# A change to a kernel

A Trainium2 kernel in raw Bass. Each change is traced through the code before it is run; then its result is given, and at the end why.

## The inputs

From the reference program:

~~~python
kernel_name = 'mk_cond_resid_d2_seqx_r8_66e575'
~~~

The reference program's inputs, by name, type and shape:

~~~text
x: float32 [8, 128, 512]
itok_B_0_15: int32 [8]
itok_Bx16_0_63: int32 [8, 16]
itok_B_207_1644: int32 [8]
L0_cond_weight: float32 [16, 512, 512]
L1_cond_Wq: float32 [4096, 512]
L1_cond_Wk: float32 [1024, 512]
L1_cond_Wv: float32 [1024, 512]
L1_cond_Wo: float32 [512, 4096]
L1_cond_q_norm_w: float32 [128]
L1_cond_k_norm_w: float32 [128]
L1_cond_k_cache: float32 [64, 32, 8, 128]
L1_cond_v_cache: float32 [64, 32, 8, 128]
~~~

## The kernel

This version passes the check below. Parts that the changes do not touch are left out, as marked.

~~~python
from contextlib import ExitStack
import numpy as np
import concourse.bass as bass
from concourse import mybir
F32 = mybir.dt.float32
F32R = mybir.dt.float32r
BF16 = mybir.dt.bfloat16
F16 = mybir.dt.float16
I32 = mybir.dt.int32
ALU = mybir.AluOpType
ACT = mybir.ActivationFunctionType
P = 128
NB = 8
NK = 8
G = 4
HID = 512
D = 128
NT = 4
NPG = 16
PSZ = 32
KEYS = 640
NU = NB * NK
# ... lines 23 to 38 left out
ROOT_D = float(np.sqrt(D))
T_BANK = (0, 1, 0, 0, 1)
NL = NB + 1
# ... lines 42 to 47 stand in the diff
NGRP = NPG // 4
HI_ACT = {(0, 6): (0, 1), (0, 7): (1, 0), (0, 8): (1, 1), (0, 9): (1, 1),
# ... lines 50 to 57 left out
    for hk in range(NK):
# ... lines 59 to 66 left out
def copies_of(period, act=False):
    if not 0 <= period < len(COPY_SP):
        return []
    first = sum(COPY_SP[:period]) + sum(COPY_ACT[:period]) + (COPY_SP[period] if act else 0)
    return [((k // NGRP + NL) % NB, k % NGRP)
            for k in range(first, first + (COPY_ACT if act else COPY_SP)[period])]
def build(nc, x, xt, lw, wall, kv, ids_lens, table, pages, qkw, consts, iota, out):
    with ExitStack() as ctx:
        def sb(name, shape, dt=F32):
            return ctx.enter_context(nc.sbuf_tensor(name, shape, dt))
        def pb(name, shape, dt=F32):
            return ctx.enter_context(nc.psum_tensor(name, shape, dt))
        def sem(name):
            return ctx.enter_context(nc.semaphore(name))
# ... lines 81 to 95 left out
        raw = sb("raw", [P, 4 * HID + 256])
        m1 = sb("m1", [P, G, D])
        m2 = sb("m2", [P, G, D])
        k1 = sb("k1", [P, D])
        k2 = sb("k2", [P, D])
        qh = sb("qh", [P, 2, G * P], F32R)
# ... lines 102 to 115 stand in the diff
        ssq = sb("ssq", [P, 2, 8])
# ... lines 117 to 143 left out
        lws = first[:, HID:5 * HID].rearrange("p (t n) -> p t n", t=4)
        upper = pr[:, G - G * (NA % 2):2 * G - G * (NA % 2), :].rearrange("p g k -> p (g k)")
        lws1 = upper[:, 0:2048].rearrange("p (t n) -> p t n", t=4)
        xts1 = upper[:, 2048:2560].rearrange("p (t n) -> p t n", t=4)
# ... lines 148 to 156 stand in the diff
            return a.bitcast(F16).rearrange("p (k n) -> p k n", n=P)
        ring_rest = pr[:, RING:2 * G, :].rearrange("p g k -> p (g k)")
# ... lines 159 to 164 stand in the diff
        T = pb("T", [P, 2, 512])
        O = pb("O", [P, 512])
# ... lines 167 to 172 stand in the diff
                                          slots("d_rawk", 2), slots("d_rawv", 2))
        d_lw = [slots("d_lwa", 4), slots("d_lwb", 1)]
        d_out = sem("d_out")
        d_copy = slots("d_copy", NB)
        d_k, d_v, d_mask, d_lenc, d_rows = (slots("d_k", 2), slots("d_v", 2), slots("d_mask", 2),
                                            sem("d_lenc"), sem("d_rows"))
        d_t1 = [slots("d_t1a", 2), slots("d_t1b", 2)]
        d_t2 = [slots("d_t2a", 2), slots("d_t2b", 2)]
        c_id0, c_ident, c_mhalf, c_mask_new = (sem("c_id0"), sem("c_ident"), sem("c_mhalf"),
                                               sem("c_mask_new"))
        c_ilf, c_tabf, c_kidx, c_kidx1, c_pos, c_ang, c_sin, c_cos = (
            sem("c_ilf"), sem("c_tabf"), sem("c_kidx"), sem("c_kidx1"), sem("c_pos"), sem("c_ang"), sem("c_sin"),
            sem("c_cos"))
        c_rope, c_ropep, c_ropew, c_lenc, c_rows = (sem("c_rope"), sem("c_ropep"), sem("c_ropew"),
                                                    sem("c_lenc"), sem("c_rows"))
        l_mm, l_add, l_t, l_hi, l_lo = (sem("l_mm"), sem("l_add"), sem("l_t"), sem("l_hi"),
                                        sem("l_lo"))
        w_hi, w_lo = slots("w_hi", NWC), slots("w_lo", NWC)
        p_q, p_kv, p_qt, p_kt, p_s, p_t, p_pv, p_y = (
            sem("p_q"), sem("p_kv"), sem("p_qt"), sem("p_kt"), sem("p_s"), sem("p_t"), sem("p_pv"),
            sem("p_y"))
# ... lines 194 to 207 stand in the diff
        kt_regs = [nc.sync.alloc_register(f"page{j}") for j in range(4)]
        id_reg = nc.sync.alloc_register("id")
        copy_regs = [nc.scalar.alloc_register(f"copied{j}") for j in range(12)]
        def bc(src, n):
            return src.unsqueeze(0).broadcast_to([P, n])
        def place(u):
            return (u - NA) % 2
        def slot(u, g):
            return G * place(u) + g if u < NA else (G * (u - NA) + g) % RING
        def lower16(u, g):
            part = slice(g % 2 * (KEYS // 2), (g % 2 + 1) * (KEYS // 2))
            return pr[:, slot(u, g - g % 2), part].bitcast(F16)
        def turned_at(u, t):
            if u == LAST:
# ... lines 222 to 236 stand in the diff
            if v >= 2 and t == 0:
                e.wait_ge(g_kc, v - 1)
# ... lines 239 to 248 left out
        def copy_page(e, b, k, number):
            rows = slice(2 if b >= NL - NB else 4, 2 * NK)
            e.dma_start(copy[rows, b, k, :].rearrange("r (s n) -> s r n", s=16),
                        kv[rows, bass.ds(number, 1), :].rearrange("r a (s n) -> (a s) r n", s=16)
                        ).then_inc(d_copy[b], 16)
        def load_k(e, v):
# ... lines 255 to 261 stand in the diff
        def l0_in(b):
# ... lines 263 to 291 left out
        def _(e):
# ... lines 293 to 326 left out
            def load_v(v):
# ... lines 328 to 335 stand in the diff
                if pair == 0:
                    if u == NA:
                        e.wait_ge(l_mm, NB)
# ... lines 339 to 345 stand in the diff
                    upper16[:, 2 * pair:2 * pair + 2, :].rearrange("p g k -> p (g k)")
                ).then_inc(d_t1[u % 2][pair], 16)
            def turn_lower(u, pair):
                if pair == 0:
# ... lines 350 to 356 stand in the diff
                    pr[:, slot(u, 2 * pair), :].bitcast(F16)
                ).then_inc(d_t2[u % 2][pair], 16)
# ... lines 359 to 387 left out
            for i in range(0, NA):
# ... lines 389 to 391 left out
                if i + 2 < NL:
                    for t in range(NT):
                        load_kt(e, kt_regs, i + 2, t)
                        if t == (1 if i else 0) and i + 3 < NB:
                            load_x(i + 3)
# ... lines 397 to 407 stand in the diff
                    turn_lower(i - 1, 1)
                if i + 1 < NU:
                    load_mask(i + 1)
                if i - 3 >= NU - NB:
                    store(i - 3)
                next_weights(i)
                if i == NA:
# ... lines 415 to 422 stand in the diff
            for half in range(2):
                e.wait_ge(v_y, NU + half)
# ... lines 425 to 428 left out
        def _(e):
            def gather_v(v, t):
                hk, b = divmod(v, NB)
                if t == 0:
# ... lines 433 to 443 stand in the diff
                ).then_inc(d_rawv[v % 2], 16)
            def minus(dst, src, hi):
                return e.tensor_tensor(dst, src, hi.bitcast(F32), ALU.subtract)
            def split_w(period, place):
                for hk, c in at_period(LO_POOL, period, place):
                    e.wait_ge(w_hi[c], hk + 1)
                    minus(wl[:, wl_cols(hk, c)], w_raw(hk, c), wh[:, wh_cols(hk, c)]
                          ).then_inc(w_lo[c], 1)
            def norm(u, g):
# ... lines 453 to 481 stand in the diff
                    e.wait_ge(p_s, 4 * (j - 1))
                minus(kl[:, j % 2, 0:512], rawk[raw_at(j)], kh[:, j % 2, 0:512]).then_inc(g_kc, 1)
            def q_sum(j):
                e.wait_ge(v_qm2, j + 1)
                e.tensor_tensor(m1[:, :, :], m1[:, :, :], m2[:, :, :], ALU.add).then_inc(q_added, 1)
# ... lines 487 to 503 left out
            def rope_part(n, part):
                src = sn if part < 2 else cs
                wt, scale = ((qw_s, -1.0), (kw_s, ROOT_D))[n]
                half = slice(64 * (part % 2), 64 * (part % 2) + 64)
                dst = tab[:, 2:NB, 2 * n + (part < 2), half]
                wv = wt[:, half].unsqueeze(1).broadcast_to([P, NB - 2, 64])
                e.wait_ge(c_sin if part < 2 else c_cos, 1)
                e.wait_ge(d_small, 16)
                e.tensor_tensor(dst, src[:, 2:NB, :], wv, ALU.mult).then_inc(c_ropew, 1)
                e.wait_ge(c_ropew, {0: 1, 2: 2, 3: 3}[part])
                e.tensor_scalar(dst, dst, -scale if part == 1 else scale, 1.0, ALU.mult,
                                ALU.mult).then_inc(c_ropep, 1)
            e.memset(ident[:, :], 0.0).then_inc(c_id0, 1)
            e.wait_ge(c_id0, 1)
# ... lines 518 to 523 stand in the diff
                gather_v(0, t)
            for t in range(2):
# ... lines 526 to 534 stand in the diff
                split_w(i, 0)
# ... lines 536 to 540 left out
                keys_lo(j)
# ... lines 542 to 553 stand in the diff
                split_w(i, 1)
# ... lines 555 to 560 left out
            for i in range(NA + 1, NU + 1):
                j, w = i + 1, i - 1
                nxt = j < NU
                split_w(i, 0)
# ... lines 565 to 581 stand in the diff
                return e.activation(dst, src, ACT.Copy)
            def split_chunk(hk, c):
                e.wait_ge(d_w[c], 16 * (hk + 1))
                wait_products(e, NWC * hk + c - NWH)
                rounded(wh[:, wh_cols(hk, c)], w_raw(hk, c)).then_inc(w_hi[c], 1)
            def split_w(period, place):
                for hk, c in at_period(HI_ACT, period, place):
                    split_chunk(hk, c)
            def l0_hi(b):
                e.wait_ge(l_t, b + 1)
# ... lines 592 to 625 stand in the diff
                else:
                    e.wait_ge(d_k[j % 2], 16 * ((j - NL) // 2 + 1))
                if j >= 2:
                    e.wait_ge(p_s, 4 * (j - 1))
                rounded(kh[:, j % 2, 0:512], rawk[raw_at(j)]).then_inc(a_kc, 1)
            def q_squares(j):
                e.wait_ge(v_qm2, j + 1)
                for r in range(G):
                    part = Q[:, r * D:(r + 1) * D]
                    made = e.activation(part, part, ACT.Square, accum_out=ssq[:, j % 2, r:r + 1])
                made.then_inc(a_sqq, 1)
            def k_squares(j):
# ... lines 638 to 647 stand in the diff
                    first_page = NPG * b + 4 * t
# ... lines 649 to 652 left out
                return pages_of
# ... lines 654 to 663 stand in the diff
                             scale=rc[:, u % 2, g:g + 1]).then_inc(a_f1, 1)
            def norm_last(g):
                e.wait_ge(v_rc, 2 * LAST + 1)
                e.activation(pr[:, slot(LAST, g), :], pr[:, slot(LAST, g), :], ACT.Copy,
                             scale=rc[:, LAST % 2, g:g + 1]).then_inc(a_norm, 1)
            def q_hi(j):
                e.wait_ge(p_qt, j + 1)
                if j >= 2:
                    e.wait_ge(p_s, 4 * (j - 1))
                rounded(qh[:, j % 2, :], T[:, 1, :]).then_inc(a_q, 1)
# ... lines 674 to 676 left out
            def exp(u, g):
                e.wait_ge(v_max, 4 * u + g + 1)
                e.activation(pr[:, slot(u, g), :], pr[:, slot(u, g), :], ACT.Exp,
                             bias=nb[:, u % 2, g:g + 1], scale=-1.0,
                             accum_out=sm[:, u % 2, g:g + 1]).then_inc(a_exp, 1)
# ... lines 682 to 706 left out
            for i in range(-1, NA + 1):
                j, w, o, lb = i + 1, i - 1, i - 2, i + 2
                real, turn = i >= 0, w >= 0
# ... lines 710 to 720 left out
                if turn:
                    p_hi(w, 0)
# ... lines 723 to 733 stand in the diff
                    copy_page(e, *place)
# ... lines 735 to 757 left out
                if real:
                    exp(i, 3)
                for place in copied[3 * len(copied) // 4:4 * len(copied) // 4]:
# ... lines 761 to 767 stand in the diff
                    upper_plane(w, 2)
                    upper_plane(w, 3)
                if real:
                    exp(i, 0)
                if nxt:
                    q_squares(j)
                if o == LAST:
                    last_output_hi(0)
# ... lines 776 to 784 stand in the diff
                if nxt:
                    q_hi(j)
                if i + 2 < NU:
                    load_k(e, i + 2)
                if i < LAST:
# ... lines 790 to 825 stand in the diff
                      ).then_inc(w_lo[c], 1)
            def split_w(period, place):
                for hk, c in at_period(LO_DVE, period, place):
                    split_chunk(hk, c)
            def rope_part(n, part, rest):
                src = sn if part < 2 else cs
                wt, scale = ((qw_s, -1.0), (kw_s, ROOT_D))[n]
# ... lines 833 to 894 left out
            def norm_last(g):
                e.wait_ge(v_rc, 2 * LAST + 2)
                e.tensor_scalar(pr[:, slot(LAST, g), :], pr[:, slot(LAST, g), :],
                                rc[:, LAST % 2, g:g + 1], None, ALU.mult).then_inc(v_norm, 1)
            def lower_plane(u, g):
                e.wait_ge(a_f1, G * (u - NA) + g + 1)
                if g % 2:
                    e.wait_ge(v_f2, G * (u - NA) + g)
                e.scalar_tensor_tensor(
# ... lines 904 to 921 stand in the diff
                e.tensor_tensor(acc[:, NB - 1, part], acc[:, NB - 1, part], last_y(half), ALU.add
# ... lines 923 to 939 left out
            def first_q_sum():
                e.wait_ge(v_qm2, 1)
                e.tensor_tensor(m1[:, :, :], m1[:, :, :], m2[:, :, :], ALU.add).then_inc(q_added, 1)
            def k_products(j):
                e.wait_ge(a_vn, j + 1)
# ... lines 945 to 947 left out
                    e.wait_ge(c_rope, 8)
# ... lines 949 to 959 stand in the diff
                else:
                    e.wait_ge(g_krst0, 1)
                e.wait_ge(v_km, j + 1)
                e.tensor_tensor_reduce(k1[:, :], k1[:, :], k2[:, :], rst[:, j % 2, 4:5], 3e38,
                                       ALU.add, ALU.min, kmin[:, :]).then_inc(v_kadd, 1)
            def q_lo(j):
                e.wait_ge(a_q, j + 1)
                minus(ql[:, j % 2, :], T[:, 1, :], qh[:, j % 2, :]).then_inc(v_q, 1)
# ... lines 968 to 988 left out
            for b in range(NB):
                made = e.tensor_scalar(ang[:, b, :], inv_s, posf[:, b:b + 1], None, ALU.mult)
# ... lines 991 to 1018 left out
            for i in range(-1, NA + 1):
                j, w, o, lb = i + 1, i - 1, i - 2, i + 2
                turn = w >= 0
                if i == 2:
                    key_rows_1()
                if o >= 0:
                    output_lo(o)
                if i >= 0:
                    largest(i, 0)
                if i == 0:
                    l0_lo(1)
                q_products(j)
# ... lines 1031 to 1034 left out
                if turn:
                    p_lo(w, 0)
                if i >= 0:
                    largest(i, 1)
                if turn:
# ... lines 1040 to 1046 stand in the diff
                if i == NA:
                    scaled_recip(i, 0)
# ... lines 1049 to 1056 left out
                if 0 <= i < NA:
                    recip(i, slice(0, 3))
# ... lines 1059 to 1064 stand in the diff
                if turn:
                    p_lo(w, 3)
                    p_lo(w, 4)
# ... lines 1068 to 1079 left out
                elif i == NA:
                    lower_plane(i, 1)
                    scaled_recip(i, 1)
                if o >= 0:
                    add_output(o)
            for i in range(NA + 1, NU + 2):
                j, w, o = i + 1, i - 1, i - 2
                real, nxt, turn = i < NU, j < NU, w < NU
                if real:
                    largest(i, 0)
                if w < LAST:
                    lower_plane(w, 2)
                if nxt:
# ... lines 1093 to 1103 left out
                if w == LAST:
                    for t in range(1, 5):
# ... lines 1106 to 1112 stand in the diff
                elif i == LAST:
                    recip(i, slice(0, 2))
                if real:
                    largest(i, 2)
                if nxt:
                    k_sum(j)
                if i < LAST:
                    lower_plane(i, 0)
# ... lines 1121 to 1126 stand in the diff
                split_w(i, 1)
                if i < LAST:
                    lower_plane(i, 1)
                elif i == LAST:
# ... lines 1131 to 1144 left out
        def _(e):
            def three(dst, lh, ll, rh, rl, first, last):
                e.matmul(dst, lh, rh, start=first, stop=False)
                e.matmul(dst, lh, rl, start=False, stop=False)
                return e.matmul(dst, ll, rh, start=False, stop=last)
            def four_turned(dst, tiles):
                for i, tile in enumerate(tiles):
                    made = e.transpose(dst[:, i * P:(i + 1) * P], tile, ident[:, :])
                return made
            def l0_part(b, t):
                xs, ws = l0_in(b)
# ... lines 1156 to 1162 stand in the diff
                    e.wait_ge(d_lw[b % 2][t], 16 * (b // 2 + 1))
                made = e.matmul(l0_bank(b), xs[:, t, :], ws[:, t, :], start=(t == 0), stop=(t == 3))
                if t == 3:
                    made.then_inc(l_mm, 1)
# ... lines 1167 to 1187 left out
            def project_kv(v):
# ... lines 1189 to 1194 left out
                for t in range(4):
                    hi = wh_cols(hk, 4 + t // 2).start + t % 2 * 256
                    lo = wl_cols(hk, 4 + t // 2).start + t % 2 * 256
                    made = three(KV[:, 0:256], xh[:, t, x_cols(b)], xl[:, t, x_cols(b)],
                                 wh[:, hi:hi + 256], wl[:, lo:lo + 256], t == 0, t == 3)
                made.then_inc(p_kv, 1)
            def scores(u, g):
                qs = slice(g * P, (g + 1) * P)
                def part(l, r, first, last):
                    for a in range(2):
                        made = e.matmul(S[:, a, 0:320], l[:, u % 2, qs],
# ... lines 1206 to 1210 left out
                if u or g:
                    e.wait_ge(v_max, 4 * u + g)
                part(qh, kh, True, False)
                if g == 0:
                    e.wait_ge(g_kc, u + 1)
                    e.wait_ge(v_kn, u + 1)
                part(qh, kl, False, False)
                if g == 0:
                    e.wait_ge(v_q, u + 1)
                part(ql, kh, False, True).then_inc(p_s, 1)
            def turn_p(u, t):
                if t == 0:
                    e.wait_ge(g_norm, 4 * u + 4)
                if t < 2 and u >= 1:
                    e.wait_ge(v_p, 5 * (u - 1) + 4 + t)
                elif t in (2, 3):
                    e.wait_ge(v_p, 5 * u + t if t == 3 else 5 * u + 1)
                elif t == 4:
                    e.wait_ge(v_q, u + 3)
                four_turned(T[:, T_BANK[t], :], [pr[:, slot(u, g), t * P:(t + 1) * P]
                                                 for g in range(G)]).then_inc(p_t, 1)
            def turn_last(t):
# ... lines 1233 to 1235 left out
                elif t == 1:
                    e.wait_ge(v_q, NU)
                elif t == 2:
                    e.wait_ge(v_max, 4 * NU)
                elif t == 4:
                    e.wait_ge(v_p, 5 * NA + 1)
# ... lines 1242 to 1276 stand in the diff
                    e.wait_ge(v_kn, NU)
                if r in (0, 2) and half == 0:
                    e.wait_ge(v_o, NU + r // 2)
                hi = wh_cols(NK - 1, 6 + r).start + 256 * half
                lo = wl_cols(NK - 1, 6 + r).start + 256 * half
                made = three(last_y(half), oh[:, r * P:(r + 1) * P], ol[:, r * P:(r + 1) * P],
                             wh[:, hi:hi + 256], wl[:, lo:lo + 256], r == 0, r == 3)
                if r == 3:
                    made.then_inc(p_y, 1)
# ... lines 1286 to 1321 left out
            for i in range(-1, NA + 1):
                j, w, o, lb = i + 1, i - 1, i - 2, i + 2
                turn, last = w >= 0, o >= 0
# ... lines 1325 to 1343 left out
                    scores(i, 2)
# ... lines 1345 to 1350 stand in the diff
                    for t in range(1, 4):
                        l0_part(1, t)
                elif lb == 2:
# ... lines 1354 to 1373 left out
                if turn:
                    times_v(w, 3)
                if last:
                    project_o(o, 3)
                if turn:
                    times_v(w, 4)
            for i in range(NA + 1, NU):
                j, w, o = i + 1, i - 1, i - 2
                nxt = j < NU
                scores(i, 0)
                if nxt:
# ... lines 1385 to 1389 left out
                if nxt:
                    project_kv(j)
                else:
                    scores(i, 1)
# ... lines 1394 to 1399 stand in the diff
                if nxt:
# ... lines 1401 to 1474 left out
~~~

## The check

Each version is built for the chip and then run in the instruction-level simulator with its race detector on. The run must end, and the outputs must be finite and agree with the reference within bounds. A version can fail by a data race, a semaphore race, a deadlock, NaN or inf, wrong values, a read of memory that it has not written, or a refusal by the build. The simulator fills memory that was never written with NaN and refuses most reads of bytes that still belong to an earlier tile. The race detector takes semaphore waits and drains, with what follows from them, as order. Queue order serves between TensorE's matmuls and transposes, except in the row-tile case below; on another engine it does not order a compute instruction's write after an earlier compute instruction's read, whatever the distance. It also counts as data races, when nothing orders them, two engines on one PSUM bank and 32-partition quadrant, reads included; two matmuls from different row tiles of one tiling mode into one bank and quadrant; and two Pool instructions in which different Q7 cores both read or both write the same 16 partitions, the cores being counted from each operand's start partition. A wait on an engine's compute instruction covers its earlier compute instructions. Most reads of SBUF or PSUM bytes last written under another tensor's name are refused, padding included.

## Change 1, to the kernel above

~~~diff
--- before.py
+++ after.py
@@ -42,6 +42,8 @@
 NA = 8
 LAST = NU - 1
 PS = 4096.0
+V_UP = 204.0 * 2 ** 23
+V_DOWN = 38.0 * 2 ** 23
 RING = 6
 COPY_SP = (0, 1, 1, 1, 1, 1, 1, 2, 0, 1, 1, 1, 1, 1)
 COPY_ACT = (2, 2, 3, 2, 2, 3, 3, 2, 1, 0, 0, 0, 0, 0)
@@ -102,14 +104,19 @@
         ql = sb("ql", [P, 2, G * P], F32R)
         kh = sb("kh", [P, 2, KEYS], F32R)
         kl = sb("kl", [P, 2, KEYS], F32R)
-        vh = sb("vh", [P, 2, NT, D], F32R)
-        vl = sb("vl", [P, 2, NT, D], F32R)
-        vnh = sb("vnh", [P, 3, D], F32R)
-        vnl = sb("vnl", [P, 3, D], F32R)
+        vraw = sb("vraw", [P, 3, (NT + 1) * D])
+        vh = sb("vh", [P, 2, NT + 1, D], F16)
+        vl = sb("vl", [P, 2, NT + 1, D], F16)
+        vjunk = sb("vjunk", [P, (NT + 1) * D], BF16)
+        vss = sb("vss", [P, 2], BF16)
+        vexp = sb("vexp", [P, 2], I32)
+        vsc = sb("vsc", [P, 2], I32)
+        vrc = sb("vrc", [P, 4], I32)
+        ones = sb("ones", [P, P], BF16)
         pr = sb("pr", [P, 2 * G, KEYS])
         turned = sb("turned", [P, 5, G * P], F16)
-        pth = sb("pth", [P, 3, G * P], F32R)
-        ptl = sb("ptl", [P, 3, G * P], F32R)
+        pth = sb("pth", [P, 3, G * P], F16)
+        ptl = sb("ptl", [P, 3, G * P], F16)
         oh = sb("oh", [P, G * P], F32R)
         ol = sb("ol", [P, G * P], F32R)
         ident = sb("ident", [P, P])
@@ -148,9 +155,7 @@
         spare = wraw[:, NWC * WC:NWL * WC]
         lws3 = spare[:, 0:2048].rearrange("p (t n) -> p t n", t=4)
         xts3 = spare[:, 2048:2560].rearrange("p (t n) -> p t n", t=4)
-        rawk = [raw[:, 2 * HID * n:2 * HID * n + HID] for n in range(2)]
-        rawv = [raw[:, 2 * HID * n + HID:2 * HID * (n + 1)].rearrange("p (t d) -> p t d", t=NT)
-                for n in range(2)]
+        rawk = [raw[:, HID * n:HID * n + HID] for n in range(2)]
         upper16 = raw[:, 2 * HID:2 * HID + G * KEYS // 2].bitcast(F16).rearrange(
             "p (g k) -> p g k", g=G)
         def plane(a):
@@ -159,6 +164,12 @@
         planes = ((plane(first[:, 0:5 * HID // 2]), plane(first[:, 5 * HID // 2:5 * HID])),
                   (plane(ring_rest), turned[:, :, :].rearrange("p t n -> p (t n)").rearrange(
                       "p (k n) -> p k n", n=P)))
+        def raw_v(u):
+            return vraw[:, u % 3, :].rearrange("p (t d) -> p t d", t=NT + 1)
+        def v_scale(u):
+            return vsc[:, u % 2:u % 2 + 1].bitcast(F32)
+        def v_back(u):
+            return vrc[:, u % 4:u % 4 + 1].bitcast(F32)
         def plane_tile(u, which, t):
             return planes[place(u)][which].rearrange("p (g t) n -> p g t n", g=G)[:, :, t, :]
         S = pb("S", [P, 2, 512])
@@ -167,6 +178,7 @@
         Q = pb("Q", [P, 512])
         KV = pb("KV", [P, 512])
         Y = pb("Y", [P, 512])
+        v_total_at = S[:, 0, 320:321]
         d_ids, d_small, d_tab, d_page, d_iota = (sem("d_ids"), sem("d_small"), sem("d_tab"),
                                                  sem("d_page"), sem("d_iota"))
         d_w, d_xt, d_x, d_rawk, d_rawv = (slots("d_w", NWC), slots("d_xt", 2), slots("d_x", 2),
@@ -194,14 +206,16 @@
         a_sqk, a_vn, a_sqq, a_exp, a_kc, a_kn, a_q, a_p, a_o = (
             sem("a_sqk"), sem("a_vn"), sem("a_sqq"), sem("a_exp"), sem("a_kc"), sem("a_kn"),
             sem("a_q"), sem("a_p"), sem("a_o"))
-        v_max, v_rc, v_qm1, v_qm2, v_km, v_vn, v_kadd = (
-            sem("v_max"), sem("v_rc"), sem("v_qm1"), sem("v_qm2"), sem("v_km"), sem("v_vn"),
-            sem("v_kadd"))
+        v_max, v_rc, v_qm1, v_qm2, v_km, v_kadd = (
+            sem("v_max"), sem("v_rc"), sem("v_qm1"), sem("v_qm2"), sem("v_km"), sem("v_kadd"))
         v_kn, v_q, v_p, v_o, v_y = sem("v_kn"), sem("v_q"), sem("v_p"), sem("v_o"), sem("v_y")
         g_vhi, g_vlo, g_kc, g_var, g_rst, g_norm = (
             sem("g_vhi"), sem("g_vlo"), sem("g_kc"), sem("g_var"), sem("g_rst"), sem("g_norm"))
         q_added, g_kvar0, g_krst0 = sem("q_added"), sem("g_kvar0"), sem("g_krst0")
-        v_sm, a_f1, v_f2, g_pl = sem("v_sm"), sem("a_f1"), sem("v_f2"), sem("g_pl")
+        v_sm, a_f1, v_f2 = sem("v_sm"), sem("a_f1"), sem("v_f2")
+        c_ones, a_vss, p_vt, v_exp, g_vs, g_vr, g_vm = (
+            sem("c_ones"), sem("a_vss"), sem("p_vt"), sem("v_exp"), sem("g_vs"), sem("g_vr"),
+            sem("g_vm"))
         a_norm, v_norm = sem("a_norm"), sem("v_norm")
         copy = nc.dram_tensor("cache_rows", (2 * NK, NB, NPG, PSZ * D), F32, kind="Internal").ap()
         mask_rows = nc.dram_tensor("mask_rows", (NB, NT * P), BF16, kind="Internal").ap()
@@ -222,15 +236,17 @@
                 return S[:, t - 2, :] if t in (2, 3) else T[:, t % 2, :]
             return T[:, T_BANK[t], :]
         def p_place(parts, u, t):
-            if u == LAST and t >= 3:
-                return (qh, ql)[parts][:, t - 3, :]
+            if u == LAST:
+                return planes[1][parts].rearrange("p k n -> p (k n)")[:, G * P * t:G * P * (t + 1)]
             return (pth, ptl)[parts][:, (5 * u + t) % 3, :]
+        def turned_part(u, t):
+            return 5 * (NA if u == LAST else u) + t
         def last_o(half):
             return Q[:, 0:256] if half == 0 else S[:, 0, 256:512]
         def last_y(half):
             return KV[:, 0:256] if half == 0 else O[:, 256:512]
         def raw_at(u):
-            return place(u) if u < NA else 0
+            return u % 2
         def taken(u):
             return 16 * ((u - NA) // 2 + 1)
         def load_kt(e, regs, v, t):
@@ -255,7 +271,7 @@
             hk, b = divmod(v, NB)
             if v < NL + NB:
                 e.wait_ge(d_copy[b], 16 * NPG)
-            e.wait_ge(g_kc, v - 1 if v <= NA else v)
+            e.wait_ge(g_kc, v - 1)
             e.dma_start(rawk[raw_at(v)].rearrange("d (k r) -> d k r", r=PSZ),
                         copy[2 * hk + 1, b].rearrange("k (d r) -> d k r", r=PSZ)
                         ).then_inc(d_k[v % 2], 16)
@@ -328,8 +344,8 @@
                 hk, b = divmod(v, NB)
                 if v < NL + NB:
                     e.wait_ge(d_copy[b], 16 * NPG)
-                e.wait_ge(g_vlo, v - 1 if v <= NA else v)
-                e.dma_start(rawv[raw_at(v)], copy[2 * hk, b].rearrange(
+                e.wait_ge(g_vlo, v - 2)
+                e.dma_start(raw_v(v)[:, 0:NT, :], copy[2 * hk, b].rearrange(
                     "k (r d) -> (k r) d", d=D).rearrange("(t p) d -> p t d", p=P)
                             ).then_inc(d_v[v % 2], 16)
             def turn_upper(u, pair):
@@ -339,7 +355,7 @@
                     elif u == NA + 1:
                         e.wait_ge(p_t, 5 * NA)
                     else:
-                        e.wait_ge(a_p, 5 * (u - 2) + 5)
+                        e.wait_ge(p_pv, 5 * (u - 2) + 5)
                 e.wait_ge(a_f1, G * (u - NA) + 2 * pair + 2)
                 e.dma_start_transpose(
                     planes[place(u)][0][:, 10 * pair:10 * pair + 10, :],
@@ -350,7 +366,7 @@
                     if u == NA:
                         e.wait_ge(l_mm, NB)
                     elif u >= NA + 2:
-                        e.wait_ge(g_pl, 5 * (u - 2 - NA) + 5)
+                        e.wait_ge(p_pv, 5 * (u - 2) + 5)
                 e.wait_ge(v_f2, G * (u - NA) + 2 * pair + 2)
                 e.dma_start_transpose(
                     planes[place(u)][1][:, 10 * pair:10 * pair + 10, :],
@@ -397,11 +413,7 @@
                 else:
                     load_k(e, i + 2)
                 for n, (b, t) in enumerate(copies_of(i)):
-                    if n == 2 and NL <= i + 2 < NA:
-                        load_v(i + 2)
                     copy_pages(b, t)
-                if len(copies_of(i)) <= 2 and NL <= i + 2 < NA:
-                    load_v(i + 2)
             for i in range(NA, NU + 2):
                 if NA <= i - 1 < LAST:
                     turn_upper(i - 1, 1)
@@ -415,8 +427,8 @@
                     load_k(e, i + 2)
                 for b, t in copies_of(i):
                     copy_pages(b, t)
-                if NL <= i < NU:
-                    load_v(i)
+                if NL <= i + 1 < NU:
+                    load_v(i + 1)
                 if i < LAST:
                     turn_upper(i, 0)
                     turn_lower(i, 0)
@@ -433,11 +445,11 @@
                     e.wait_ge(c_kidx, 1)
                     if hk == 1:
                         e.wait_ge(c_kidx1, 1)
-                    if v >= 2:
-                        e.wait_ge(g_vlo, v - 1)
+                    if v >= 3:
+                        e.wait_ge(g_vlo, v - 2)
                 rows_of = (kidx, kidx1)[hk]
                 e.indirect_dma_start(
-                    out=rawv[raw_at(v)][:, t, :], out_offset=None,
+                    out=raw_v(v)[:, t, :], out_offset=None,
                     in_=kv.rearrange("c a (r d) -> (c a r) d", d=D),
                     in_offset=bass.IndirectOffsetOnAxis(
                         ap=rows_of[:, NT * b + t:NT * b + t + 1], axis=0)
@@ -453,29 +465,23 @@
                 e.wait_ge(v_rc, 2 * u + (2 if g == 3 else 1))
                 e.tensor_scalar(pr[:, slot(u, g), :], pr[:, slot(u, g), :], rc[:, u % 2, g:g + 1],
                                 1.0, ALU.mult, ALU.mult).then_inc(g_norm, 1)
-            def p_lo(u, t):
-                i = 5 * u + t
-                if t == 0:
-                    for pair in range(2):
-                        e.wait_ge(d_t2[u % 2][pair], taken(u))
-                e.wait_ge(p_pv, i - 2)
-                if u == NA and t < 3:
-                    e.wait_ge(v_p, 5 * NA)
-                e.tensor_scalar(ptl[:, i % 3, :].rearrange("p (g n) -> p g n", g=G),
-                                plane_tile(u, 1, t), 1.0 / PS, 1.0, ALU.mult, ALU.mult
-                                ).then_inc(g_pl, 1)
-            def values_hi(u):
-                if u < NL:
-                    e.wait_ge(d_rawv[u % 2], 64 * (u // 2 + 1))
-                else:
-                    e.wait_ge(d_v[u % 2], 16 * ((u - NL) // 2 + 1))
+            def values(u):
+                e.wait_ge(v_exp, u + 1)
+                e.tensor_scalar(vsc[:, u % 2:u % 2 + 1], vexp[:, u % 2:u % 2 + 1], -1.0, V_UP,
+                                ALU.mult, ALU.add).then_inc(g_vs, 1)
+                e.tensor_scalar(vrc[:, u % 4:u % 4 + 1], vexp[:, u % 2:u % 2 + 1], 1.0, V_DOWN,
+                                ALU.mult, ALU.add).then_inc(g_vr, 1)
+                e.wait_ge(g_vs, u + 1)
+                e.tensor_scalar(raw_v(u), raw_v(u), v_scale(u), 1.0, ALU.mult, ALU.mult
+                                ).then_inc(g_vm, 1)
                 if u >= 2:
                     e.wait_ge(p_pv, 5 * (u - 1))
-                e.tensor_scalar(vh[:, u % 2, :, :], rawv[raw_at(u)], 1.0, 1.0, ALU.mult, ALU.mult
+                e.wait_ge(g_vm, u + 1)
+                e.tensor_scalar(vh[:, u % 2, :, :], raw_v(u), 1.0, 1.0, ALU.mult, ALU.mult
                                 ).then_inc(g_vhi, 1)
-            def values_lo(u):
                 e.wait_ge(g_vhi, u + 1)
-                minus(vl[:, u % 2, :, :], rawv[raw_at(u)], vh[:, u % 2, :, :]).then_inc(g_vlo, 1)
+                e.tensor_tensor(vl[:, u % 2, :, :], raw_v(u), vh[:, u % 2, :, :], ALU.subtract
+                                ).then_inc(g_vlo, 1)
             def keys_lo(j):
                 e.wait_ge(a_kc, j + 1)
                 if j >= 2:
@@ -518,6 +524,7 @@
             e.affine_select(out=ident[:, :], in_=ident[:, :], compare_op=ALU.not_equal, fill=1.0,
                             base=0, pattern=[[-1, P]], channel_multiplier=1).then_inc(c_ident, 1)
             e.memset(mhalf[:, :], -0.5).then_inc(c_mhalf, 1)
+            e.memset(ones[:, :], 1.0).then_inc(c_ones, 1)
             e.memset(mask[:, :, NT * P:KEYS], 0.0).then_inc(c_mask_new, 1)
             e.wait_ge(c_mhalf, 1)
             for t in range(NT):
@@ -526,9 +533,6 @@
                 gather_v(1, t)
             for i in range(-1, NA + 1):
                 j = i + 1
-                if 0 < i < NA:
-                    values_hi(i)
-                    values_lo(i)
                 if 1 < j < NL:
                     gather_v(j, 0)
                     gather_v(j, 1)
@@ -542,12 +546,11 @@
                 if i == -1:
                     gather_v(1, 2)
                     gather_v(1, 3)
-                elif i == 0:
-                    values_hi(i)
-                    values_lo(i)
                 if 1 < j < NL:
                     gather_v(j, 2)
                     gather_v(j, 3)
+                if 0 <= i < NA:
+                    values(i)
                 if 0 <= i < NA:
                     for g in range(3):
                         norm(i, g)
@@ -565,17 +568,10 @@
                 if nxt:
                     keys_lo(j)
                     q_sum(j)
-                values_hi(w)
                 if nxt:
                     scales(j)
-                values_lo(w)
-                if w < LAST:
-                    for t in range(3):
-                        p_lo(w, t)
+                values(w)
                 split_w(i, 1)
-                if w < LAST:
-                    p_lo(w, 3)
-                    p_lo(w, 4)
         @block.scalar
         def _(e):
             def rounded(dst, src):
@@ -592,34 +588,26 @@
                 rounded(xh[:, :, x_cols(b)], Q[:, :].rearrange("p (t n) -> p t n", t=4)
                         ).then_inc(l_hi, 1)
             def p_hi(u, t):
-                i = 5 * u + t
-                if u < NA:
-                    e.wait_ge(p_t, i + 1)
-                elif u == LAST:
-                    e.wait_ge(p_t, 5 * NA + t + 1)
-                elif t == 0:
-                    for pair in range(2):
-                        e.wait_ge(d_t1[u % 2][pair], taken(u))
-                if u == LAST and t >= 3:
-                    e.wait_ge(p_s, 4 * (u + t - 3))
-                elif i >= 3:
-                    e.wait_ge(p_pv, i - 2)
-                if u < NA or u == LAST:
-                    rounded(p_place(0, u, t), turned_at(u, t)).then_inc(a_p, 1)
-                else:
-                    e.activation(pth[:, i % 3, :].rearrange("p (g n) -> p g n", g=G),
-                                 plane_tile(u, 0, t), ACT.Copy, scale=1.0 / PS).then_inc(a_p, 1)
+                e.wait_ge(p_t, turned_part(u, t) + 1)
+                if u == LAST:
+                    e.wait_ge(p_pv, 5 * (LAST - 1))
+                elif 5 * u + t >= 3:
+                    e.wait_ge(p_pv, 5 * u + t - 2)
+                e.activation(p_place(0, u, t), turned_at(u, t), ACT.Copy, scale=PS).then_inc(a_p, 1)
             def output_hi(o):
                 e.wait_ge(p_pv, 5 * o + 5)
                 if o >= 1:
                     e.wait_ge(p_y, 4 * o)
-                rounded(oh[:, :], O[:, :]).then_inc(a_o, 1)
+                e.wait_ge(g_vr, o + 1)
+                e.activation(oh[:, :], O[:, :], ACT.Copy, scale=v_back(o)).then_inc(a_o, 1)
             def last_output_hi(half):
                 e.wait_ge(p_pv, 5 * LAST + 1 + half)
                 if half == 0:
                     e.wait_ge(p_y, 4 * LAST)
+                    e.wait_ge(g_vr, NU)
                 part = slice(256 * half, 256 * half + 256)
-                rounded(oh[:, part], last_o(half)).then_inc(a_o, 1)
+                e.activation(oh[:, part], last_o(half), ACT.Copy, scale=v_back(LAST)
+                             ).then_inc(a_o, 1)
             def keys_hi(j):
                 if j < NL:
                     e.wait_ge(d_rawk[j % 2], 256 * (j // 2 + 1))
@@ -638,10 +626,21 @@
                 e.wait_ge(p_kv, j + 1)
                 e.activation(KV[:, 384:512], KV[:, 0:128], ACT.Square,
                              accum_out=ssq[:, j % 2, 4:5]).then_inc(a_sqk, 1)
-            def new_v_hi(j):
+            def new_v(j):
                 if j >= 3:
-                    e.wait_ge(p_pv, 5 * (j - 2))
-                rounded(vnh[:, j % 3, :], KV[:, 128:256]).then_inc(a_vn, 1)
+                    e.wait_ge(g_vlo, j - 2)
+                rounded(raw_v(j)[:, NT, :], KV[:, 128:256]).then_inc(a_vn, 1)
+            def v_squares(u):
+                if u < NL:
+                    e.wait_ge(d_rawv[u % 2], 64 * (u // 2 + 1))
+                else:
+                    e.wait_ge(d_v[u % 2], 16 * ((u - NL) // 2 + 1))
+                if u >= 2:
+                    e.wait_ge(p_vt, u - 1)
+                e.wait_ge(a_vn, u + 1)
+                with nc.allow_low_precision(reason="picks a power of two alone"):
+                    e.activation(vjunk[:, :], vraw[:, u % 3, :], ACT.Square,
+                                 accum_out=vss[:, u % 2:u % 2 + 1]).then_inc(a_vss, 1)
             def copied_pages(period):
                 pages_of = []
                 for n, (b, t) in enumerate(copies_of(period, act=True)):
@@ -654,10 +653,7 @@
             def upper_plane(u, g):
                 n = u - NA
                 e.wait_ge(v_rc, 2 * (NA + n) + g // 2 + 1)
-                if n == 0:
-                    e.wait_ge(g_kc, NA)
-                    e.wait_ge(g_vlo, NA)
-                else:
+                if n > 0:
                     e.wait_ge(d_t1[(u - 1) % 2][g // 2], taken(u - 1))
                     e.wait_ge(v_f2, G * (n - 1) + g + 1)
                 e.activation(upper16[:, g, :], pr[:, slot(u, g), :], ACT.Copy,
@@ -723,11 +719,12 @@
                     p_hi(w, 1)
                 if i == -1:
                     k_squares(j)
-                    new_v_hi(j)
+                    new_v(j)
                 q_squares(j)
                 if i >= 0:
+                    v_squares(i)
                     k_squares(j)
-                    new_v_hi(j)
+                    new_v(j)
                 if real:
                     exp(i, 1)
                 for place in copied[1 * len(copied) // 4:2 * len(copied) // 4]:
@@ -761,7 +758,7 @@
                     copy_page(e, *place)
             for i in range(NA + 1, NU + 2):
                 j, w, o = i + 1, i - 1, i - 2
-                real, nxt, turn = i < NU, j < NU, w < NU
+                real, nxt = i < NU, j < NU
                 if nxt:
                     keys_hi(j)
                 if w < LAST:
@@ -776,9 +773,11 @@
                     last_output_hi(1)
                 elif w != LAST:
                     output_hi(o)
+                if real:
+                    v_squares(i)
                 if nxt:
                     k_squares(j)
-                    new_v_hi(j)
+                    new_v(j)
                 if real:
                     exp(i, 1)
                 split_w(i, 0)
@@ -790,36 +789,35 @@
                     upper_plane(i, 0)
                 elif i == LAST:
                     norm_last(0)
-                    p_hi(w, 0)
                     exp(i, 2)
                     norm_last(1)
-                    p_hi(w, 1)
                     exp(i, 3)
-                if turn and i != LAST:
+                if w == LAST:
                     p_hi(w, 0)
-                if w == LAST:
                     output_hi(w - 1)
-                if turn and i != LAST:
                     p_hi(w, 1)
                 if i < LAST:
                     exp(i, 2)
-                if turn:
+                if w == LAST:
                     p_hi(w, 2)
                 if nxt:
                     new_k_hi(j)
                 if i < LAST:
                     upper_plane(i, 1)
-                if turn:
+                if w == LAST:
                     p_hi(w, 3)
                 if i < LAST:
                     exp(i, 3)
                 split_w(i, 1)
-                if turn:
+                if w == LAST:
                     p_hi(w, 4)
         @block.vector
         def _(e):
             def minus(dst, src, hi):
                 return e.tensor_tensor(dst, src, hi.bitcast(F32), ALU.subtract)
+            def less_scaled(dst, src, scale, hi):
+                return e.scalar_tensor_tensor(out=dst, in0=src, scalar=scale, in1=hi.bitcast(F32),
+                                              op0=ALU.mult, op1=ALU.subtract)
             def split_chunk(hk, c):
                 e.wait_ge(w_hi[c], hk + 1)
                 minus(wl[:, wl_cols(hk, c)], w_raw(hk, c), wh[:, wh_cols(hk, c)]
@@ -904,18 +902,25 @@
                     out=lower16(u, g), in0=pr[:, slot(u, g), :], scalar=rc[:, u % 2, g:g + 1],
                     in1=upper16[:, g, :], op0=ALU.mult, op1=ALU.subtract).then_inc(v_f2, 1)
             def p_lo(u, t):
-                i = 5 * u + t
-                e.wait_ge(a_p, i + 1)
-                minus(p_place(1, u, t), turned_at(u, t), p_place(0, u, t)).then_inc(v_p, 1)
+                e.wait_ge(a_p, turned_part(u, t) + 1)
+                e.scalar_tensor_tensor(out=p_place(1, u, t), in0=turned_at(u, t), scalar=PS,
+                                       in1=p_place(0, u, t), op0=ALU.mult, op1=ALU.subtract
+                                       ).then_inc(v_p, 1)
+            def v_exponent(u):
+                e.wait_ge(p_vt, u + 1)
+                if u >= 2:
+                    e.wait_ge(g_vr, u - 1)
+                e.tensor_scalar(vexp[:, u % 2:u % 2 + 1], v_total_at.bitcast(I32), 24, 23,
+                                ALU.logical_shift_right, ALU.logical_shift_left).then_inc(v_exp, 1)
             def q_part(v, which):
                 return tab[:, v % NB, which, :].unsqueeze(1).broadcast_to([P, G, D])
             def output_lo(o):
                 e.wait_ge(a_o, o + 1)
-                minus(ol[:, :], O[:, :], oh[:, :]).then_inc(v_o, 1)
+                less_scaled(ol[:, :], O[:, :], v_back(o), oh[:, :]).then_inc(v_o, 1)
             def last_output_lo(half):
                 e.wait_ge(a_o, NU + half)
                 part = slice(256 * half, 256 * half + 256)
-                minus(ol[:, part], last_o(half), oh[:, part]).then_inc(v_o, 1)
+                less_scaled(ol[:, part], last_o(half), v_back(LAST), oh[:, part]).then_inc(v_o, 1)
             def last_add(half):
                 e.wait_ge(p_y, 4 * LAST + 1 + half)
                 part = slice(256 * half, 256 * half + 256)
@@ -949,11 +954,6 @@
                 e.tensor_tensor(k1[:, :], KV[:, 0:128], tab[:, j % NB, 2, :], ALU.mult)
                 e.tensor_tensor(halves(k2[:, :])[:, ::-1, :], halves(KV[:, 0:128]),
                                 halves(tab[:, j % NB, 3, :]), ALU.mult).then_inc(v_km, 1)
-            def new_v_lo(j):
-                e.wait_ge(a_vn, j + 1)
-                if j >= 3:
-                    e.wait_ge(p_pv, 5 * (j - 2))
-                minus(vnl[:, j % 3, :], KV[:, 128:256], vnh[:, j % 3, :]).then_inc(v_vn, 1)
             def k_sum(j):
                 if j:
                     e.wait_ge(g_rst, j + 1)
@@ -1040,7 +1040,6 @@
                     p_lo(w, 1)
                 split_w(i, 0)
                 k_products(j)
-                new_v_lo(j)
                 if i == 0:
                     for part in range(2):
                         rope_part(1, part, 1)
@@ -1059,6 +1058,7 @@
                 if 2 < lb < NB:
                     l0_add(lb)
                 if i >= 0:
+                    v_exponent(i)
                     largest(i, 3)
                 if i == NA:
                     lower_plane(i, 0)
@@ -1106,7 +1106,6 @@
                         p_lo(w, t)
                 split_w(i, 0)
                 if nxt:
-                    new_v_lo(j)
                     k_products(j)
                 if i < LAST:
                     scaled_recip(i, 0)
@@ -1121,6 +1120,7 @@
                 if nxt:
                     q_lo(j)
                 if real:
+                    v_exponent(i)
                     largest(i, 3)
                 if nxt:
                     new_k_lo(j)
@@ -1156,7 +1156,8 @@
                 if t == 0:
                     e.wait_ge(d_xt[b % 2], 16 * (b // 2 + 1))
                     if b >= 4:
-                        e.wait_ge(v_vn, b)
+                        e.wait_ge(v_km, b)
+                        e.wait_ge(a_vn, b)
                     elif b >= 1:
                         e.wait_ge(l_add, b)
                 if b == 0 or t == 0:
@@ -1242,35 +1243,40 @@
                 four_turned(turned_at(LAST, t),
                             [pr[:, slot(LAST, g), t * P:(t + 1) * P] for g in range(G)]
                             ).then_inc(p_t, 1)
+            def v_total(u):
+                if u == 0:
+                    e.wait_ge(c_ones, 1)
+                e.wait_ge(a_vss, u + 1)
+                if u >= 1:
+                    e.wait_ge(v_exp, u)
+                e.matmul(v_total_at, ones[:, :], vss[:, u % 2:u % 2 + 1], start=True, stop=True
+                         ).then_inc(p_vt, 1)
             def times_v(u, t):
-                i = 5 * u + t
                 if t == 0:
                     e.wait_ge(g_vlo, u + 1)
-                    e.wait_ge(v_vn, u + 1)
                     if u >= 1:
                         e.wait_ge(v_o, u)
+                    if u >= NA:
+                        for pair in range(2):
+                            e.wait_ge(d_t1[u % 2][pair], taken(u))
+                            e.wait_ge(d_t2[u % 2][pair], taken(u))
                 if u < NA:
-                    e.wait_ge(v_p, i + 1)
+                    e.wait_ge(v_p, 5 * u + t + 1)
+                    ph, pl = p_place(0, u, t), p_place(1, u, t)
                 else:
-                    e.wait_ge(a_p, i + 1)
-                    e.wait_ge(g_pl, i + 1 - 5 * NA)
-                hi = vh[:, u % 2, t, :] if t < NT else vnh[:, u % 3, :]
-                lo = vl[:, u % 2, t, :] if t < NT else vnl[:, u % 3, :]
-                three(O[:, :], hi, lo, pth[:, i % 3, :], ptl[:, i % 3, :], t == 0, t == 4
+                    ph, pl = plane_tile(u, 0, t), plane_tile(u, 1, t)
+                three(O[:, :], vh[:, u % 2, t, :], vl[:, u % 2, t, :], ph, pl, t == 0, t == NT
                       ).then_inc(p_pv, 1)
             def last_times_v(t, half):
                 u, part = LAST, slice(256 * half, 256 * half + 256)
                 if t == 0 and half == 0:
                     e.wait_ge(g_vlo, NU)
-                    e.wait_ge(v_vn, NU)
                     e.wait_ge(a_sqq, NU)
                 if half == 0:
-                    e.wait_ge(v_p, 5 * NA + t + 1)
-                hi = vh[:, u % 2, t, :] if t < NT else vnh[:, u % 3, :]
-                lo = vl[:, u % 2, t, :] if t < NT else vnl[:, u % 3, :]
-                made = three(last_o(half), hi, lo, p_place(0, u, t)[:, part],
-                             p_place(1, u, t)[:, part], t == 0, t == 4)
-                if t == 4:
+                    e.wait_ge(v_p, turned_part(u, t) + 1)
+                made = three(last_o(half), vh[:, u % 2, t, :], vl[:, u % 2, t, :],
+                             p_place(0, u, t)[:, part], p_place(1, u, t)[:, part], t == 0, t == NT)
+                if t == NT:
                     made.then_inc(p_pv, 1)
             def last_project(r, half):
                 if r == 0 and half == 0:
@@ -1345,6 +1351,8 @@
                 if turn:
                     turn_p(w, 2)
                 turn_q(j)
+                if i >= 0:
+                    v_total(i)
                 if lb == 1:
                     l0_part(1, 0)
                     turn_k(j)
@@ -1394,6 +1402,7 @@
                 scores(i, 2)
                 if nxt:
                     turn_q(j)
+                v_total(i)
                 for r in range(G if nxt else 2):
                     project_o(o, r)
                 scores(i, 3)
~~~

### Trace

1. The diff, hunk by hunk.
- Constants `V_UP`, `V_DOWN`.
- New tiles `vraw` (three slots), `vjunk`, `vss`, `vexp`, `vsc`, `vrc`, `ones`; `vh`, `vl`, `pth`, `ptl` become F16; `vnh`, `vnl` go.
- `rawk[n]` moves to `raw[:, 512n:512n+512]`; `rawv` goes.
- Views `raw_v`, `v_scale`, `v_back`; `v_total_at = S[:, 0, 320:321]`.
- Semaphores `v_vn`, `g_pl` go; seven arrive.
- `p_place(LAST)` moves into `planes[1]`; `turned_part`; `raw_at = u % 2`.
- Sync: `load_k` waits `g_kc >= v-1`; `load_v` waits `g_vlo >= v-2` and is issued as `load_v(i+1)`; `turn_upper`, `turn_lower` wait `p_pv`.
- Pool: `gather_v` into `vraw`; `values` replaces `values_hi`, `values_lo`, `p_lo`; memset of `ones`.
- ScalarE: `p_hi`, `output_hi` scaled; `new_v`, `v_squares`; `upper_plane` loses two waits.
- VectorE: `less_scaled`, `p_lo`, `v_exponent`; `new_v_lo` goes.
- TensorE: `l0_part` waits; `v_total`; `times_v` reads the planes directly.

2. Layout of `raw`. `rawk` covers columns 0 to 1023; `upper16` covers 1024 to 2303. They no longer overlap, so the two waits dropped from `upper_plane` guard nothing now. `load_k(10)` fills slot 0 after `g_kc >= 9`, which is `keys_lo(8)`, the last reader, itself behind `a_kc >= 9`.

3. Slots of `vraw`. `NL = 9`. Units 0 to 8 are gathered; the loop from `i = 8` issues `load_v(9)` up to `load_v(63)`, none missing. `load_v(9)` writes slot 0 after `g_vlo >= 7`, the end of `values(6)`, which follows `v_squares(6)` through `a_vss`, `p_vt`, `v_exp`. `new_v(j)` waits `g_vlo >= j-2`, the same guard. Can `load_v(11)` add to `d_v[1]` before `v_squares(9)` has passed its wait of 16? It needs `g_vlo >= 9`, the end of `values(8)`. Pool runs `values(w)` for `w = 8` at period 9, and `values(8)` by its own waits needs only `v_squares(8)`. `load_v(11)` is issued at sync period 10, after `turn_lower(9, 1)`, which waits `v_f2 >= 8`, `lower_plane(9, 3)`. That sits on VectorE in period 10, behind `v_exponent(9)`, which follows `v_squares(9)`. That chain orders it. For the gathers, `gather_v(2, 0)` has no `g_vlo` wait now and adds to `d_rawv[0]`, where `v_squares(0)` waits for 64. It is issued at the top of Pool period 1, after `values(0)` waited `v_exp >= 1`, so it follows `v_squares(0)`. Likewise `gather_v(3)` follows `values(1)`.

4. Bank `S[:, 0]`. `v_total(i)` writes column 320 on all quadrants, after `scores(i, 2)` on TensorE. VectorE reads that bank in `largest(i, 2)`. Is the write ordered after that read? `v_total` waits `a_vss >= i+1` and `v_exp >= i` only. `turn_q(j)` stands just before it and its waits are left out. Second loop, `i = 9`: `v_squares(9)` is issued between `exp(9, 0)` and `exp(9, 1)`, so `a_vss` carries only `v_max >= 37`, `largest(9, 0)`. `scores(9, 2)` waits `v_max >= 38`, `largest(9, 1)`. `largest(9, 2)` raises `v_max` to 39, and the first printed TensorE wait for 39 is in `scores(9, 3)`, issued after `v_total(9)`.

5. Could `turn_q(j)` supply the order? On VectorE the printed sequence is `largest(i, 2)`, `k_sum(j)`, then `q_lo(j)`. `q_lo(j)` follows `q_hi(j)`, which follows `turn_q(j)`. `turn_q` turns the query tiles, so its input precedes it from `q_sum(j)` on Pool; `q_sum` waits `v_qm2`, issued on VectorE ahead of `k_products` and of `largest(i, 2)`. The printed lines give no path from `largest(i, 2)` to `turn_q(j)`. The last trip needs no unseen line there: at `i = 63`, `nxt` is false, `turn_q` is skipped, and `v_total(63)` follows `scores(63, 2)` directly. Its waits are `a_vss >= 64`, which ScalarE raises before `exp(63, 1)`, and `v_exp >= 63`, which is `v_exponent(62)` of the previous period. Neither follows `largest(63, 2)`.

6. Is the order given the other way round? `largest(i, 2)` has its body left out; it consumes the scores, counted by `p_s`, which `scores(i, 2)` raises before `v_total(i)` is issued. The diff does not touch `largest`, and `p_vt` is a new semaphore waited only in `v_squares` and `v_exponent`; on VectorE `v_exponent(i)` comes after `largest(i, 2)` in the second loop. So a TensorE write to bank `S[:, 0]` and a VectorE read of scores in that bank are unordered. The columns differ, 320 against 0 to 319, but the Trainium skill, "PSUM — Partial Sum Buffer", states that two engines on one bank and quadrant collide even at different addresses, and the check counts this as a data race.

7. The read side of the total. `v_exponent(i)` waits `p_vt >= i+1` and reads column 320. `scores(i, 3)` follows `v_total(i)` and waits `v_max >= 4i+3`, `largest(i, 2)`. VectorE issues `v_exponent(i)` after `largest(i, 2)` and before `largest(i, 3)`. Hence `scores(i, 3)` may write `S[:, 0, 0:320]` as soon as `largest(i, 2)` ends, while `v_exponent(i)` reads the same bank. Nothing in `scores` waits `v_exp`; with `g = 3` its only wait is the `v_max` one. In the second loop `project_o` lies between, with waits left out; the output split it consumes precedes that point on VectorE in the first loop (`output_lo(o)` at the top). This is a second conflict on the same bank, on every unit from 0.

8. Accumulation bits. `v_total` has `start=True` and clears the bank's bits after the group of `scores(i, 2)` is complete; `scores(i, 3)` opens with `start=True`. No sum is broken.

9. `vjunk`. `v_squares(u)` overwrites it after waiting `p_vt >= u-1`, which follows `v_squares(u-2)`; the write of `u-1` is covered only if some ScalarE wait follows it. `exp(u-1, 3)` waits `v_max >= 4u`, after `v_exponent(u-1)`, which closes it.

10. `vexp`. `v_exponent(u)` waits `g_vr >= u-1`, covering both Pool reads of `values(u-2)`. Pool runs `values(8)` in period 9 while `v_exponent(9)` needs only `values(7)`; no cycle. `vrc` has four slots, and `values(u)` overwrites that of `u-4` after `v_exp >= u+1`, long after `output_lo(u-4)` on VectorE.

11. Arithmetic. With biased exponent E of the total, `vexp` holds `(E >> 1) << 23`. The scale has exponent `204 - (E >> 1)`; for E = 143 that is 133, a factor 64, keeping values below 2^15. The return exponent is `38 + 71 = 109`; the product is 2^(6-18) = 2^-12, cancelling `PS`. All are multiples of 2^23, exact in fp32.

12. Build. The bf16 accumulator is wrapped in `allow_low_precision`; matmul pairs are F16 with F16 and BF16 with BF16; Pool touches SBUF only. Added bytes per partition are about 7680 + 5120 + 1280 + 256 against 8192 + 3072 + 6144 removed, so space shrinks. The F32R read of `oh` through `bitcast(F32)` is unchanged in kind.

13. Weighing. No printed line points to a refusal or a deadlock, and the values appear right. The total was placed in the live score bank, and two pairs lack order by the printed waits: `v_total` against `largest(i, 2)`, and `scores(i, 3)` against `v_exponent(i)`. The detector goes by waits, so the finding does not depend on timing and should appear at unit 0. The forecast is a PSUM bank conflict on `S[:, 0]`, reported as a data race.

Verdict before the run: it fails with a data race (chance of passing: 7 in 100).

### Result

The version failed with a data race.

~~~text
PsumBankConflict: PSUM bank conflict (core 0): DVE READ(S) and the earlier PE WRITE(S) both use PSUM bank 0, partitions 0-31, and nothing orders them: the earlier instruction is PE instruction #144 and engine DVE is only synchronized with PE instructions through #139.
Prior Instruction I-12616 :  PE Matmult wait:S[a_vss]>=1 out=[dt.float32@S_set+320:[[1024, 128], [1, 1]]] in=[dt.bfloat16@vss_set:[[2, 128], [1, 1]], dt.bfloat16@ones_set:[[128, 128], [1, 128]]] start_tensor_calc=True stop_tensor_calc=True tile_size=(128, 128) tile_position=(0, 0)  update:S[p_vt]++1
Current Instruction I-8948 : DVE TENSOR_TENSOR_REDUCE_ADD_MIN wait:S[p_s]>=3 out=[dt.float32@pr_set+1280:[[5120, 128], [1, 640]], dt.float32@nb_set+2:[[8, 128], [1, 1]]] in=[dt.float32@S_set:[[1024, 128], [512, 2], [1, 320]], dt.bfloat16@mask_set:[[1280, 128], [1, 640]], 300000000000000000000000000000000000000, dt.float32@rst_set+2:[[16, 128], [1, 1]]] isa_opcode=174 verify=True op_name=TENSOR_TENSOR_REDUCE_ADD_MIN rd1_en=True subdim=0 shape=CustomDveShape.TTSS imm2=0.0 row=1 perf_max=0 stateful=False 
~~~

## Trying a fix

Steps 4 to 6 found this: PE #144 is `v_total(0)` writing `S` column 320, the DVE read is `largest(0, 2)`, and #139 is as far as its wait `p_s>=3` reaches. Step 7's pair, `scores(i, 3)` against `v_exponent(i)`, needs its own wait.

~~~diff
--- before.py
+++ after.py
@@ -1054,4 +1054,6 @@
                 k_sum(j)
                 q_lo(j)
+                if i >= 0:
+                    v_exponent(i)
                 if 0 <= i < NA:
                     recip(i, slice(0, 3))
@@ -1059,5 +1061,4 @@
                     l0_add(lb)
                 if i >= 0:
-                    v_exponent(i)
                     largest(i, 3)
                 if i == NA:
@@ -1114,4 +1115,5 @@
                 if real:
                     largest(i, 2)
+                    v_exponent(i)
                 if nxt:
                     k_sum(j)
@@ -1121,5 +1123,4 @@
                     q_lo(j)
                 if real:
-                    v_exponent(i)
                     largest(i, 3)
                 if nxt:
@@ -1212,4 +1213,6 @@
                 if u or g:
                     e.wait_ge(v_max, 4 * u + g)
+                if g == 3:
+                    e.wait_ge(v_exp, u + 1)
                 part(qh, kh, True, False)
                 if g == 0:
@@ -1248,6 +1251,5 @@
                     e.wait_ge(c_ones, 1)
                 e.wait_ge(a_vss, u + 1)
-                if u >= 1:
-                    e.wait_ge(v_exp, u)
+                e.wait_ge(v_max, 4 * u + 3)
                 e.matmul(v_total_at, ones[:, :], vss[:, u % 2:u % 2 + 1], start=True, stop=True
                          ).then_inc(p_vt, 1)
@@ -1403,7 +1405,7 @@
                 if nxt:
                     turn_q(j)
-                v_total(i)
                 for r in range(G if nxt else 2):
                     project_o(o, r)
+                v_total(i)
                 scores(i, 3)
                 if nxt:
~~~

Bank `S[:, 0]` now passes in turn from `largest(i, 2)` to `v_total(i)`, `v_exponent(i)` and `scores(i, 3)`. The new risk is a deadlock; `v_exponent` moves up and the second loop's `v_total` moves behind `project_o`. In the first loop the left-out lines around `largest(i, 2)` and `scores(i, 3)` decide this, likely harmlessly. A second fault elsewhere in this large change may still be hidden, since the run stopped at unit 0. Chance of passing: 66 in 100.

The patched version passed the check.

The run confirms that the version with both waits is ordered; it was not run on a chip. It tests no hunk alone, so step 7's pair and the need for the three moves stay unproven. The patch cures the fault and keeps the change, at the price of more order: TensorE waits for `largest(i, 2)` before each total, and for `v_exponent(i)` before `scores(i, 3)`. The forecast guessed at left-out lines of the first loop.

## Why change 1 failed

The rule that decides the case is in the Trainium skill, "PSUM — Partial Sum Buffer": two engines on one bank and quadrant need order even at disjoint columns. Before the change, `scores` waited `v_max >= 4 * u + g` before writing, which kept its writes clear of `largest`.

By that page a chip would be harmed when the accesses overlap: `PSUM_COLLISION`, status 1004, and mostly wrong data for the reader (not run).

The trace in hindsight. Steps 4 to 6 hold, and step 6 named the pair that the message reports. Two wordings are loose: step 4's "only" leaves out the `c_ones` wait at unit 0, and step 3's "needs only" leaves out the `p_pv >= 35` wait of `values(8)`. Neither bears on the race.

The counts were worked for units 9 and 63, and unit 0 was only asserted in step 13. The message confirms unit 0.

Steps 4 to 6 rested on the left-out bodies of `turn_q` and `largest`. The message settles both for unit 0: the read covers columns 0 to 319 of both banks of `S`, and no order exists.

Step 7's "on every unit from 0" rests on left-out lines, and no run shows that pair: the patched version orders it, but the failing run stopped at the first one. Step 3 placed `lower_plane(9, 3)` from left-out lines.

To carry over. When a change puts a small result into spare columns of a PSUM bank already in use, check the new write and the new read against every other engine's access to that bank and quadrant. Disjoint columns give no protection, so each such pair needs an order made by waits or drains.
